# A change to a kernel

A Trainium2 kernel in raw Bass for eight cores. Each change is traced through the code before it is run; then its result is given, and at the end why.

## The inputs

From the reference program:

~~~python
kernel_name = 'mk_seq_postln_d1_jaxref_1024_e2a92d'
~~~

The reference program's inputs, by name, type and shape, before any split over the cores:

~~~text
L0_attn_x: float32 [1, 16384, 1024]
L0_attn_time_mix_k: float32 [1, 1, 1024]
L0_attn_time_mix_v: float32 [1, 1, 1024]
L0_attn_time_mix_r: float32 [1, 1, 1024]
L0_attn_time_decay: float32 [16, 64]
L0_attn_time_first: float32 [16, 64]
L0_attn_Wk: float32 [1024, 1024]
L0_attn_Wv: float32 [1024, 1024]
L0_attn_Wr: float32 [1024, 1024]
L0_attn_Wo: float32 [1024, 1024]
L0_attn_ln_g: float32 [1024]
L0_attn_ln_b: float32 [1024]
L0_ffn_gate_w: float32 [8, 1024]
L0_ffn_w_up: float32 [8, 2048, 1024]
L0_ffn_w_down: float32 [8, 1024, 2048]
L0_ffn_expert_bias: float32 [8]
~~~

## The kernel

This version passes the check below. Parts that the changes do not touch are left out, as marked.

~~~python
import contextlib
import numpy as np
import concourse.bass as bass
import concourse.mybir as mybir
from concourse.bass_utils import run_bass_kernel_spmd
F32 = mybir.dt.float32
BF16 = mybir.dt.bfloat16
I32 = mybir.dt.int32
U8 = mybir.dt.uint8
AF = mybir.ActivationFunctionType
ALU = mybir.AluOpType
AX = mybir.AxisListType
NCORES = 8
C = 1024
KC = 8
TC = 2048
WARM = 512
TT = 512
NT = 1 + TC // TT
NE = 8
HID = 2048
HC = HID // 128
LN_EPS = 1e-5
NEG = -1e30
NSUB = TC // 128
# ... lines 26 to 46 stand in the diff
class Signal:
    def __init__(self, sem, known):
        self.sem = sem
# ... lines 50 to 52 left out
    def up(self, *event, step=1):
        self.n += step
        self.found[event] = self.n
        return self.sem, step
    def at(self, *event):
        return self.known[event] if self.known is not None else 1
# ... lines 59 to 73 stand in the diff
    xr_d = nc.dram_tensor("xr", [TC, C], F32, kind="ExternalInput").ap()
    wk_d = nc.dram_tensor("wk", [128, KC * C], F32, kind="ExternalInput").ap()
# ... lines 76 to 87 stand in the diff
        def sb(name, shape, dt):
            return st.enter_context(nc.sbuf_tensor(name, shape, dt))
        W8 = sb("W8", [128, NSLOT * QE * 2], U8)
        XTN = KC * (TT + 1)
        F8 = sb("F8", [128, 4 * XTN + 6 * 8192 + 4096], U8)
        CONST = sb("CONST", [128, CSTW], F32)
        CONSTB = sb("CONSTB", [128, 384], BF16)
# ... lines 95 to 99 left out
        PRE = sb("PRE", [128, 32], BF16)
        CUM = sb("CUM", [128, NE], BF16)
        BOTH = sb("BOTH", [128, 32], BF16)
# ... lines 103 to 105 left out
        DI2 = sb("DI2", [128, NSUB], I32)
        PI1 = sb("PI1", [128, NSUB], I32)
        PI2 = sb("PI2", [128, NSUB], I32)
# ... lines 109 to 119 stand in the diff
            return CONST[:, lo + a:(hi if b is None else lo + b)]
        TRI = CONSTB[:, 0:128]
        ONEB = CONSTB[:, 128:256]
        IDB = CONSTB[:, 256:384]
        IDF = c("ident")
        SL = 2 * QE
        SLOT = [W8[:, i * SL:(i + 1) * SL].bitcast(BF16) for i in range(NSLOT)]
        WKT, WVT, WRT, WOT = [w.rearrange("p (k m) -> p k m", k=KC) for w in SLOT[0:4]]
        O = W8[:, 4 * SL:4 * SL + 8192].bitcast(BF16).rearrange("p (k t) -> p k t", k=KC)
# ... lines 129 to 135 left out
        GT = W8[:, 6 * SL + 8192:6 * SL + 12288].bitcast(F32).rearrange("p (k t) -> p k t", k=KC)
        WOS = W8[:, 5 * SL:7 * SL].bitcast(F32).rearrange("p (k m) -> p k m", k=KC)
        KB, KV, A, D = [[W8[:, 7 * SL + 4096 * n + 2048 * i:7 * SL + 4096 * n + 2048 * (i + 1)].bitcast(F32)
# ... lines 139 to 142 left out
        CV = F8[:, 4 * XTN + 49152:4 * XTN + 53248].bitcast(F32)
        XG = F8[:, 0:16384].bitcast(BF16).rearrange("p (n c) -> p n c", n=RING)
# ... lines 145 to 151 stand in the diff
        YA = W8[:, 4 * SL:8 * SL].bitcast(BF16).rearrange("p (n c) -> p n c", n=2 * NSUB)
        X1L = F8[:, 0:32768].bitcast(BF16).rearrange("p (n c) -> p n c", n=NSUB)
        OUT = W8[:, 0:4 * SL].bitcast(F32).rearrange("p (n c) -> p n c", n=NSUB)
        U = [st.enter_context(nc.psum_tensor(f"U{i}", [128, 1024], F32)) for i in range(4)]
        P = [U[i // 2][:, (i % 2) * 512:(i % 2) * 512 + 512] for i in range(8)]
        PB = [p.bitcast(BF16) for p in P]
        sg = {s: Signal(st.enter_context(nc.semaphore(s)), known and known[s]) for s in SIGNALS}
        sem = {s: st.enter_context(nc.semaphore(s)) for s in LOADS}
        wsem = [st.enter_context(nc.semaphore(f"w{i}")) for i in range(NSLOT)]
        gsem = [st.enter_context(nc.semaphore(f"rows{s}")) for s in range(RING)]
        ysem = [sem["d_y0"], sem["d_y1"], sem["d_y2"]]
        tsem = [st.enter_context(nc.semaphore(f"ya{i}")) for i in range(NSUB)]
        xrsem = [sem["d_xr0"], sem["d_xr1"], sem["d_xr2"], sem["d_xr3"]]
        def up(name, *event):
            return sg[name].up(*event)
        V, S, T_, G, SY = nc.vector, nc.scalar, nc.tensor, nc.gpsimd, nc.sync
        blk = st.enter_context(nc.Block())
        LAST = NT - 1
        @blk.tensor
        def _(eng):
            def wait(name, *event):
                eng.wait_ge(sg[name].sem, sg[name].at(*event))
            def project(bank, w, x, mc):
                for kc in range(KC):
                    ins = T_.matmul(P[bank], w[:, kc, mc * 128:(mc + 1) * 128], x[:, kc, :],
                                    start=(kc == 0), stop=(kc == KC - 1))
                return ins
            def gate_round(t, m, bank):
                j, half = divmod(m, 2)
# ... lines 181 to 254 left out
            def out_proj(t):
                if t == 1:
                    wait("v_wo", KC - 1)
                for j in range(4):
                    if j >= 2:
                        wait("v_z", t, j - 2)
                    for n in range(2):
                        for kc in range(KC):
                            ins = T_.matmul(P[2 + 2 * (j % 2) + n], O[:, kc, j * 128:(j + 1) * 128],
# ... lines 264 to 269 left out
            for n in range(2):
                T_.matmul(P[4 + n], ONES, ACCG[:, n * 512:(n + 1) * 512], start=True, stop=True)
                ins = T_.matmul(P[6 + n], ONES, ACCB[:, n * 512:(n + 1) * 512],
# ... lines 273 to 292 left out
            logits(LAST, 3)
            rank(LAST)
# ... lines 295 to 365 stand in the diff
                eng.wait_ge(sg[name].sem, sg[name].at(*event))
            def mix(t, kc, name, dst, tm):
# ... lines 368 to 442 left out
                V.tensor_tensor(MSQ, MEAN, MEAN, ALU.mult).then_inc(*up("v_st", t, "sq"))
                wait("v_st", t, "sq")
                V.tensor_tensor(VAR, VAR, MSQ, ALU.subtract).then_inc(*up("v_st", t, "var"))
# ... lines 446 to 458 left out
                V.tensor_scalar(mean, s_, 1.0 / C, None, ALU.mult).then_inc(*up("v_ln", t, j, "m"))
                wait("a_sq", t, j)
                wait("v_ln", t, j, "m")
                V.tensor_tensor(sq, mean, mean, ALU.mult).then_inc(*up("v_ln", t, j, "sq"))
# ... lines 463 to 465 left out
                V.tensor_tensor(var, var, sq, ALU.subtract).then_inc(*up("v_ln", t, j, "v"))
# ... lines 467 to 482 left out
                V.tensor_reduce(M1, by_e(src), AX.X, ALU.max).then_inc(*up("v_mask", t, n, "max"))
# ... lines 484 to 489 left out
                V.tensor_reduce(F1, by_e(PR), AX.X, ALU.max).then_inc(*up("v_mask", t, n, "first"))
# ... lines 491 to 508 left out
                V.tensor_copy(PRE[:, 0:8], CUM[:, :]).then_inc(*up("v_mask", t, "p0"))
# ... lines 510 to 520 left out
                    V.tensor_tensor(TM, m[:, q:q + 32], SC, ALU.mult).then_inc(*up("v_mask", t, "w", i))
# ... lines 522 to 525 left out
            def places(t):
                q = (t - 1) * 32
                wait("p_rank", t)
                V.tensor_tensor(DD, U[3][:, 512 + 64:512 + 96], c("ebase"), ALU.add
                                ).then_inc(*up("v_dst", t, "d"))
                wait("v_dst", t, "d")
                for i, (m, d, di, tmp) in enumerate(((MASK1, D1, DI1, TM), (MASK2, D2, DI2, TN))):
                    V.tensor_tensor(tmp, m[:, q:q + 32], DD, ALU.mult).then_inc(*up("v_dst", t, "m", i))
                    wait("v_dst", t, "m", i)
                    V.tensor_reduce(d[:, 4 * t - 4:4 * t], by_e(tmp), AX.X, ALU.add
                                    ).then_inc(*up("v_dst", t, "s", i))
                    wait("v_dst", t, "s", i)
                    V.tensor_copy(di[:, 4 * t - 4:4 * t], d[:, 4 * t - 4:4 * t]
                                  ).then_inc(*up("v_dst", t, "i", i))
# ... lines 540 to 567 left out
                if t > 1:
                    masks(t - 1)
# ... lines 570 to 674 stand in the diff
                    wait("v_fin", a, name, "x")
# ... lines 676 to 746 stand in the diff
                return LASTS[:, k * NSUB + i:k * NSUB + i + 1]
            def sum_a(i):
                eng.wait_ge(tsem[i], 32)
# ... lines 750 to 785 left out
        def _(eng):
            def wait(name, *event):
                eng.wait_ge(sg[name].sem, sg[name].at(*event))
# ... lines 789 to 818 left out
            def square(t, j):
                wait("v_z", t, j)
                if t > 1:
                    eng.wait_ge(sem["d_x1"], 16 * 4 * (t - 1))
                S.activation(X1B[:, j, :], ZX[:, j, :], AF.Square, accum_out=small(1, j)
                             ).then_inc(*up("a_sq", t, j))
                wait("v_ln", t, j, "v")
                S.activation(small(4, j), small(3, j), AF.Sqrt).then_inc(*up("a_root", t, j))
# ... lines 827 to 860 left out
                normal(t, 3)
            for m in range(8):
# ... lines 863 to 889 stand in the diff
                if i < NSUB:
                    wait("v_z2", i)
                    S.activation(JUNK[:, 1024 * (i % 2):1024 * (i % 2) + 1024], OUT[:, i, :], AF.Square,
                                 accum_out=col(1, i)).then_inc(*up("a_ss", i))
# ... lines 894 to 900 left out
        def _(eng):
            def wait(name, *event):
                eng.wait_ge(sg[name].sem, sg[name].at(*event))
# ... lines 904 to 919 left out
            def scatter(t):
                if t == 1:
                    eng.wait_ge(sem["d_pad"], 16)
                for j in range(4):
                    n = 4 * t - 4 + j
                    for i, di in enumerate((DI1, DI2)):
                        wait("v_dst", t, "i", i)
# ... lines 927 to 949 stand in the diff
            G.memset(TOK[:, :], 0.0).then_inc(*up("g_one"))
            G.dma_start(CONSTB[:, :], cstb_d).then_inc(sem["d_cstb"], 16)
            G.dma_start(WKT, wk_d.rearrange("p (k m) -> p k m", k=KC)).then_inc(sem["d_wk"], 16)
            G.dma_start(WVT, wv_d.rearrange("p (k m) -> p k m", k=KC)).then_inc(sem["d_wv"], 16)
            for kc in range(KC):
                delta(0, kc)
            G.dma_start(WRT, wr_d.rearrange("p (k m) -> p k m", k=KC)).then_inc(sem["d_wr"], 16)
# ... lines 957 to 974 stand in the diff
            load(0, 1)
            load(0, 2)
            load(0, 3)
# ... lines 978 to 994 stand in the diff
            for i in range(NSUB):
                for k, pi in enumerate((PI1, PI2)):
# ... lines 997 to 1002 left out
        def _(eng):
            def wait(name, *event):
                eng.wait_ge(sg[name].sem, sg[name].at(*event))
# ... lines 1006 to 1020 left out
            for t in range(1, NT):
# ... lines 1022 to 1031 left out
                for j in range(4):
                    wait("a_x1b", t, j)
                    r = (t - 1) * TT + j * 128
                    SY.dma_start(x1_d[r:r + 128, :], X1B[:, j, :]
                                 ).then_inc(sem["d_x1"], 16)
            eng.wait_ge(sem["d_pad"], 16)
# ... lines 1038 to 1046 stand in the diff
            eng.wait_ge(sem["d_out"], 16 * NSUB)
            for i in range(3):
                eng.wait_ge(ysem[i], 16 * len(range(i, NBLK, 3)))
    return nc, {s: sg[s].found for s in SIGNALS}
def build_nc():
    _, counts = build_once(None)
# ... lines 1053 to 1060 left out
def kernel(L0_attn_x, L0_attn_time_mix_k, L0_attn_time_mix_v, L0_attn_time_mix_r,
# ... lines 1062 to 1065 left out
    def put(name, value):
        lo, hi = CST[name]
        cst[:, lo:hi] = value
    def vec(v):
        return np.asarray(v, np.float32).reshape(KC, 128).T
    cst = np.zeros((128, CSTW), np.float32)
# ... lines 1072 to 1080 left out
    put("ident", np.eye(128, dtype=np.float32))
    put("eb", np.tile(np.asarray(L0_ffn_expert_bias, np.float32).reshape(1, NE), (1, 4)))
    put("pri", np.tile(NE - np.arange(NE), 4)[None, :])
# ... lines 1084 to 1096 stand in the diff
    def chunks(w):
        r, n = w.shape
        return np.ascontiguousarray(w.reshape(r // 128, 128, n).transpose(1, 0, 2).reshape(128, -1))
    def square(w):
        return chunks(np.asarray(w, np.float32).T)
    up = np.asarray(L0_ffn_w_up, np.float32).transpose(0, 2, 1)
    down = np.asarray(L0_ffn_w_down, np.float32).transpose(0, 2, 1)
# ... lines 1104 to 1113 stand in the diff
        lo = core * TC - (WARM + 1)
        hi = (core + 1) * TC
        xs = np.zeros((WARM + 1 + TC, C), np.float32)
# ... lines 1117 to 1127 left out
~~~

## The check

Each version is built for the chip and then run in the instruction-level simulator with its race detector on. The run must end, and the outputs must be finite and agree with the reference within bounds. A version can fail by a data race, a semaphore race, a deadlock, NaN or inf, wrong values, a read of memory that it has not written, or a refusal by the build. The simulator fills memory that was never written with NaN and refuses most reads of bytes that still belong to an earlier tile.

## Change 1, to the kernel above

~~~diff
--- before.py
+++ after.py
@@ -26,21 +26,23 @@
 QE = 8192
 NSLOT = 8
 RING = 8
-TILES = (4, 4, 3, 2, 2, 2, 2, 1)
-WIDTH = (4, 4, 4, 4, 4, 3, 3, 4)
-for _i in range(NE):
-    assert TILES[_i] * WIDTH[_i] * 128 >= min(TC, 2 * TC // (_i + 1))
-LIST = [(_i, _t) for _i in range(NE) for _t in range(TILES[_i])]
-NLIST = len(LIST)
-FIRST = [sum(WIDTH[_i] for _i, _ in LIST[:_n]) for _n in range(NLIST + 1)]
-NBLK = FIRST[NLIST]
-FIRST_OF = [FIRST[LIST.index((_i, 0))] for _i in range(NE)]
+KINDS = {4: 4, 2: 8, 1: 8}
+BASE = {4: 0, 2: 16, 1: 32}
+TABLE = {4: 0, 2: 4, 1: 12}
+NBLK = 40
+ORDER = [(w, k) for r in range(4) for w, k in ((4, r), (1, 2 * r), (2, 2 * r), (1, 2 * r + 1), (2, 2 * r + 1))]
+NLIST = len(ORDER)
+WIDTH = [w for w, _ in ORDER]
+FIRST = [sum(WIDTH[:_n]) for _n in range(NLIST + 1)]
+PLACE = [BASE[w] + w * k for w, k in ORDER]
+COLUMN = [TABLE[w] + k for w, k in ORDER]
+assert FIRST[NLIST] == NBLK
 CST = {}
 _n = 0
 for _name, _w in (("tmk", 8), ("tmv", 8), ("tmr", 8), ("td", 8), ("tf", 8), ("g", 8), ("b", 8),
                   ("gate", 64), ("ident", 128), ("eb", 32), ("pri", 32), ("ebase", 32),
-                  ("token", 16), ("k128", 16), ("before", 64), ("iota", 16), ("ktiles", 32),
-                  ("wrow", 16), ("prow1", 1), ("width", 8), ("yfirst", 8), ("e2k", 8)):
+                  ("token", 16), ("k128", 16), ("k512", 4), ("lt", 64), ("eq", 8), ("j", 1),
+                  ("iota1", 40), ("erow", 128), ("wrow", 8), ("e2k", 8)):
     CST[_name] = (_n, _n + _w)
     _n += _w
 CSTW = _n
@@ -59,15 +61,15 @@
 def view(t, first, *dims, partitions=128):
     return bass.AP(t, first, [[t.shape[1], partitions], *[list(d) for d in dims]])
 SIGNALS = ("p_k", "p_v", "p_r", "p_stat", "p_wo", "p_round", "p_logit", "p_rank", "p_setup", "p_count",
-           "p_up", "p_dn", "p_xt", "p_yt",
+           "p_up", "p_dn", "p_xt",
            "a_dec", "a_k", "a_osq", "a_cvec", "a_sq", "a_root", "a_x1b", "a_x1", "a_gt", "a_score",
            "a_relu", "a_xt", "a_ss", "a_sd", "a_out",
            "v_tm", "v_mixk", "v_mixv", "v_mixr", "v_kv", "v_scan", "v_state", "v_wkv", "v_o", "v_acc",
-           "v_wo", "v_st", "v_z", "v_ln", "v_mask", "v_pre", "v_dst", "v_tab", "v_fin", "v_h", "v_y", "v_yb",
+           "v_wo", "v_st", "v_z", "v_ln", "v_mask", "v_pre", "v_dst", "v_tab", "v_fin", "v_h", "v_yb",
            "v_z1", "v_z2", "v_nm", "v_set",
            "g_d", "g_x", "g_one")
 LOADS = ("d_cst", "d_cstb", "d_pad", "d_tok", "d_wk", "d_wv", "d_wr", "d_wo", "d_x", "d_x1", "d_sc",
-         "d_xr0", "d_xr1", "d_xr2", "d_xr3", "d_x1in", "d_out", "d_y0", "d_y1", "d_y2")
+         "d_xr0", "d_xr1", "d_xr2", "d_xr3", "d_wb", "d_x1in", "d_out", "d_y0", "d_y1", "d_y2")
 def build_once(known):
     nc = bass.Bass("TRN2", target_bir_lowering=False)
     xt_d = nc.dram_tensor("xt", [NT, 128, KC * (TT + 1)], F32, kind="ExternalInput").ap()
@@ -76,12 +78,13 @@
     wv_d = nc.dram_tensor("wv", [128, KC * C], F32, kind="ExternalInput").ap()
     wr_d = nc.dram_tensor("wr", [128, KC * C], F32, kind="ExternalInput").ap()
     wo_d = nc.dram_tensor("wo", [128, KC * C], F32, kind="ExternalInput").ap()
-    wx_d = nc.dram_tensor("wx", [NE * 16 * 128, QE // 4], F32, kind="ExternalInput").ap()
+    wx_d = nc.dram_tensor("wx", [NE * 8 * 128, QE // 2], F32, kind="ExternalInput").ap()
     cst_d = nc.dram_tensor("cst", [128, CSTW], F32, kind="ExternalInput").ap()
     cstb_d = nc.dram_tensor("cstb", [128, 384], F32, kind="ExternalInput").ap()
     out_d = nc.dram_tensor("out", [TC, C], F32, kind="ExternalOutput").ap()
     tok_d = nc.dram_tensor("tok", [NE * TC, 1], F32, kind="Internal").ap()
     x1_d = nc.dram_tensor("x1", [TC, C], BF16, kind="Internal").ap()
+    wb_d = nc.dram_tensor("wb", [NE * 8 * 128, QE // 2], BF16, kind="Internal").ap()
     y_d = nc.dram_tensor("y", [NBLK * 128, C], BF16, kind="Internal").ap()
     st = contextlib.ExitStack()
     with st:
@@ -109,11 +112,11 @@
         WW1 = sb("WW1", [128, NSUB], F32)
         WW2 = sb("WW2", [128, NSUB], F32)
         RT = sb("RT", [128, 320], F32)
-        EX = sb("EX", [128, 96], F32)
+        EX = sb("EX", [128, 112], F32)
         TOK = sb("TOK", [128, 128], F32)
-        ONEHOT = sb("ONEHOT", [128, 128], F32)
-        IDX = sb("IDX", [128, 128], I32)
-        WIDX = sb("WIDX", [128, 128], I32)
+        ONEHOT = sb("ONEHOT", [128, NBLK], F32)
+        IDX = sb("IDX", [128, NBLK], I32)
+        WIDX = sb("WIDX", [128, 8 * NLIST], I32)
         LASTS = sb("LASTS", [128, 6 * NSUB], F32)
         def c(name, a=0, b=None):
             lo, hi = CST[name]
@@ -145,7 +148,6 @@
         XTT = [F8[:, 16384 + 8192 * i:24576 + 8192 * i].bitcast(BF16).rearrange("p (k t) -> p k t", k=KC)
                for i in range(2)]
         HT = F8[:, 32768:49152].bitcast(BF16).rearrange("p (k t) -> p k t", k=HC)
-        YT = F8[:, 49152:57344].bitcast(BF16).rearrange("p (k t) -> p k t", k=KC)
         RE = [F8[:, 57344 + 1024 * i:58368 + 1024 * i].bitcast(BF16) for i in range(2)]
         YB = [F8[:, 59392 + 2048 * i:61440 + 2048 * i].bitcast(BF16) for i in range(3)]
         JUNK = HT.rearrange("p k t -> p (k t)")
@@ -295,71 +297,59 @@
             T_.matmul(P[6][:, 0:8], ONEB, CUM[:, :], start=True, stop=True
                       ).then_inc(*up("p_count", 0))
             wait("v_tab", "hot")
+            T_.matmul(P[6][:, 16:16 + NBLK], c("erow"), ONEHOT[:, :], start=True, stop=True
+                      ).then_inc(*up("p_count", 1))
             eng.wait_ge(sem["d_tok"], 16)
-            T_.matmul(P[6][:, 64:192], TOK[:, :], ONEHOT[:, :], start=True, stop=True
-                      ).then_inc(*up("p_count", 1))
-            def rows_t(blk, n, b):
+            T_.matmul(P[0][:, 64:64 + NBLK], TOK[:, :], ONEHOT[:, :], start=True, stop=True
+                      ).then_inc(*up("p_count", 2))
+            def rows_t(blk):
                 eng.wait_ge(gsem[blk % RING], 16 * (blk // RING + 1))
                 if blk >= 2:
                     wait("a_xt", blk - 2)
                 for k in range(KC):
-                    ins = T_.transpose(PB[4 + blk % 2][:, k * 128:(k + 1) * 128],
+                    ins = T_.transpose(PB[2 + blk % 2][:, k * 128:(k + 1) * 128],
                                        XG[:, blk % RING, k * 128:(k + 1) * 128], IDB)
                 ins.then_inc(*up("p_xt", blk))
-            def results_t(blk, n, b):
-                wait("v_y", n, KC - 1)
+            def weights(n, quarter):
+                eng.wait_ge(wsem[4 * (n % 2) + quarter], 32 * (n // 2 + 1))
+                return SLOT[4 * (n % 2) + quarter]
+            def up_group(n):
+                cols = 128 * WIDTH[n]
+                wait("a_xt", FIRST[n + 1] - 1)
+                for hb in range(HC):
+                    if hb % 8 == 0:
+                        w = weights(n, hb // 8).rearrange("p (k m) -> p k m", k=KC)
+                    if hb >= 2:
+                        wait("a_relu", n, hb - 2)
+                    elif n > 0:
+                        wait("a_relu", n - 1, HC - 2 + hb)
+                    for k in range(KC):
+                        ins = T_.matmul(P[hb % 2][:, 0:cols], w[:, k, (hb % 8) * 128:(hb % 8 + 1) * 128],
+                                        XTT[n % 2][:, k, 0:cols], start=(k == 0), stop=(k == KC - 1))
+                    ins.then_inc(*up("p_up", n, hb))
+            def down_block(n, b):
+                blk = FIRST[n] + b
                 if blk >= 2:
                     wait("v_yb", blk - 2)
-                for k in range(KC):
-                    ins = T_.transpose(PB[6 + blk % 2][:, k * 128:(k + 1) * 128],
-                                       YT[:, k, b * 128:(b + 1) * 128], IDB)
-                ins.then_inc(*up("p_yt", blk))
-            def weights(i, quarter):
-                q = 4 * i + quarter
-                eng.wait_ge(wsem[q % NSLOT], 64 * (q // NSLOT + 1))
-            def up_tile(n):
-                i, t = LIST[n]
-                cols = 128 * WIDTH[i]
-                wait("a_xt", FIRST[n + 1] - 1)
-                for hb in range(HC):
-                    if t == 0 and hb % 8 == 0:
-                        weights(i, hb // 8)
-                    w = SLOT[(4 * i + hb // 8) % NSLOT].rearrange("p (k m) -> p k m", k=KC)
-                    if hb >= 4:
-                        wait("a_relu", n, hb - 4)
-                    elif n > 0:
-                        wait("v_y", n - 1, 4 + hb)
-                    for k in range(KC):
-                        ins = T_.matmul(P[hb % 4][:, 0:cols], w[:, k, (hb % 8) * 128:(hb % 8 + 1) * 128],
-                                        XTT[n % 2][:, k, 0:cols], start=(k == 0), stop=(k == KC - 1))
-                    ins.then_inc(*up("p_up", n, hb))
-            def down_tile(n):
-                i, t = LIST[n]
-                cols = 128 * WIDTH[i]
-                wait("v_h", n, HC - 1)
-                for db in range(KC):
-                    if t == 0 and db % 4 == 0:
-                        weights(i, 2 + db // 4)
-                    w = SLOT[(4 * i + 2 + db // 4) % NSLOT].rearrange("p (k m) -> p k m", k=HC)
-                    if db >= 4:
-                        wait("v_y", n, db - 4)
+                for half in range(2):
+                    w = weights(n, 2 + half).rearrange("p (k m) -> p k m", k=HC)
                     for k in range(HC):
-                        ins = T_.matmul(P[db % 4][:, 0:cols], w[:, k, (db % 4) * 128:(db % 4 + 1) * 128],
-                                        HT[:, k, 0:cols], start=(k == 0), stop=(k == HC - 1))
-                    ins.then_inc(*up("p_dn", n, db))
+                        ins = T_.matmul(P[4 + 2 * (blk % 2) + half], HT[:, k, b * 128:(b + 1) * 128],
+                                        w[:, k, :], start=(k == 0), stop=(k == HC - 1))
+                    ins.then_inc(*up("p_dn", n, b, half))
             wait("v_tab", "idx")
-            for b in range(WIDTH[0]):
-                rows_t(b, 0, b)
+            for blk in range(WIDTH[0]):
+                rows_t(blk)
             for n in range(NLIST):
-                up_tile(n)
-                for b in range(4):
-                    if n > 0 and FIRST[n - 1] + b < FIRST[n]:
-                        results_t(FIRST[n - 1] + b, n - 1, b)
-                    if n + 1 < NLIST and FIRST[n + 1] + b < FIRST[n + 2]:
-                        rows_t(FIRST[n + 1] + b, n + 1, b)
-                down_tile(n)
-            for b in range(WIDTH[-1]):
-                results_t(FIRST[NLIST - 1] + b, NLIST - 1, b)
+                up_group(n)
+                for b in range(WIDTH[n]):
+                    if n + 1 < NLIST:
+                        for r in range(WIDTH[n + 1]):
+                            if r * WIDTH[n] // WIDTH[n + 1] == b:
+                                rows_t(FIRST[n + 1] + r)
+                    if b == 0:
+                        wait("v_h", n, HC - 1)
+                    down_block(n, b)
         @blk.vector
         def _(eng):
             def wait(name, *event):
@@ -570,105 +560,95 @@
             places(LAST - 1)
             masks(LAST)
             wait("v_pre", LAST)
-            def e8(first, inner):
-                return view(EX, first, [0, 8], [1, 8]) if inner else view(EX, first, [1, 8], [0, 8])
-            def k8(name, inner):
-                return view(CONST, CST[name][0], [0, 8], [1, 8]) if inner else \
-                    view(CONST, CST[name][0], [1, 8], [0, 8])
-            ROWS, PLACE, WHO, SROWS, BLKS, PER, PER128, EPER = range(0, 64, 8)
-            X8 = view(RT, 0, [8, 8], [1, 8])
-            Y8 = view(RT, 64, [8, 8], [1, 8])
-            OH = view(RT, 128, [8, 8], [1, 8])
+            ROWS, FOURS, TWOS, ONE_S, C4, D2_, D1_, REST, BLKS, KTWO, KONE, SEL = (
+                0, 8, 16, 24, 32, 40, 48, 56, 64, 72, 73, 80)
+            def ex(first, n=8):
+                return EX[:, first:first + n]
             wait("p_count", 0)
-            V.tensor_copy(EX[:, 0:8], P[6][:, 0:8]).then_inc(*up("v_tab", "n"))
+            V.tensor_copy(ex(ROWS), P[6][:, 0:8]).then_inc(*up("v_tab", "n"))
             wait("v_tab", "n")
-            V.tensor_tensor(X8, e8(ROWS, True), e8(ROWS, False), ALU.is_equal
-                            ).then_inc(*up("v_tab", "same"))
-            V.tensor_tensor(Y8, e8(ROWS, True), e8(ROWS, False), ALU.is_gt
-                            ).then_inc(*up("v_tab", "more"))
-            wait("v_tab", "same")
-            V.tensor_tensor(RT[:, 0:64], RT[:, 0:64], c("before"), ALU.mult
-                            ).then_inc(*up("v_tab", "first"))
-            wait("v_tab", "first")
-            V.tensor_tensor(RT[:, 0:64], RT[:, 0:64], RT[:, 64:128], ALU.add
-                            ).then_inc(*up("v_tab", "ahead"))
-            wait("v_tab", "ahead")
-            V.tensor_reduce(EX[:, 8:16], X8, AX.X, ALU.add).then_inc(*up("v_tab", "place"))
-            wait("v_tab", "place")
-            V.tensor_tensor(OH, e8(PLACE, True), k8("iota", False), ALU.is_equal
-                            ).then_inc(*up("v_tab", "oh"))
-            wait("v_tab", "oh")
-            V.tensor_tensor(X8, OH, k8("iota", True), ALU.mult).then_inc(*up("v_tab", "who8"))
-            V.tensor_tensor(Y8, OH, e8(ROWS, True), ALU.mult).then_inc(*up("v_tab", "rows8"))
-            wait("v_tab", "who8")
-            V.tensor_reduce(EX[:, 16:24], X8, AX.X, ALU.add).then_inc(*up("v_tab", "who"))
-            wait("v_tab", "who")
-            V.scalar_tensor_tensor(view(WIDX, 0, [16, 8], [1, 16]), view(EX, WHO, [1, 8], [0, 16]),
-                                   2048.0, view(CONST, CST["wrow"][0], [0, 8], [1, 16]),
-                                   ALU.mult, ALU.add).then_inc(*up("v_tab", "widx"))
-            places(LAST)
-            wait("v_tab", "rows8")
-            V.tensor_reduce(EX[:, 24:32], Y8, AX.X, ALU.add).then_inc(*up("v_tab", "srows"))
-            wait("v_tab", "srows")
-            K16 = view(RT, 192, [16, 8], [1, 16])
-            V.tensor_tensor(K16, view(EX, SROWS, [1, 8], [0, 16]),
+            K16, K4 = view(RT, 192, [16, 8], [1, 16]), view(RT, 0, [4, 8], [1, 4])
+            V.tensor_tensor(K16, view(EX, ROWS, [1, 8], [0, 16]),
                             view(CONST, CST["k128"][0], [0, 8], [1, 16]), ALU.is_gt
                             ).then_inc(*up("v_tab", "over"))
+            V.tensor_tensor(K4, view(EX, ROWS, [1, 8], [0, 4]),
+                            view(CONST, CST["k512"][0], [0, 8], [1, 4]), ALU.is_gt
+                            ).then_inc(*up("v_tab", "over4"))
             wait("v_tab", "over")
-            V.tensor_reduce(EX[:, 32:40], K16, AX.X, ALU.add).then_inc(*up("v_tab", "blks"))
-            wait("v_tab", "blks")
-            V.tensor_tensor(view(RT, 0, [4, 8], [1, 4]), view(EX, BLKS, [1, 8], [0, 4]),
-                            view(CONST, CST["ktiles"][0], [4, 8], [1, 4]), ALU.is_gt
-                            ).then_inc(*up("v_tab", "full"))
-            wait("v_tab", "full")
-            V.tensor_reduce(EX[:, 40:48], view(RT, 0, [4, 8], [1, 4]), AX.X, ALU.add
-                            ).then_inc(*up("v_tab", "per"))
-            wait("v_tab", "per")
-            TB = view(RT, 32, [4, 8], [1, 4])
-            V.tensor_tensor(TB, view(EX, PER, [1, 8], [0, 4]),
-                            view(CONST, CST["iota"][0], [0, 8], [1, 4]), ALU.mult
-                            ).then_inc(*up("v_tab", "tb"))
-            V.tensor_tensor(view(RT, 64, [4, 32], [1, 4]), view(CONST, CST["iota"][0], [0, 32], [1, 4]),
-                            view(EX, PER, [1, 8], [0, 16]), ALU.is_lt).then_inc(*up("v_tab", "in"))
-            wait("v_tab", "tb")
-            JB = RT[:, 192:320]
-            V.tensor_tensor(view(RT, 192, [4, 32], [1, 4]), view(RT, 32, [1, 32], [0, 4]),
-                            view(CONST, CST["iota"][0], [0, 32], [1, 4]), ALU.add
-                            ).then_inc(*up("v_tab", "jb"))
-            wait("v_tab", "jb")
-            V.tensor_tensor(ONEHOT[:, :], JB, view(EX, BLKS, [1, 8], [0, 16]), ALU.is_lt
-                            ).then_inc(*up("v_tab", "left"))
-            V.scalar_tensor_tensor(JB, view(EX, WHO, [1, 8], [0, 16]), 16.0, JB, ALU.mult, ALU.add
-                                   ).then_inc(*up("v_tab", "m"))
-            wait("v_tab", "m")
-            wait("v_tab", "in")
-            V.scalar_tensor_tensor(JB, JB, 1.0, RT[:, 64:192], ALU.add, ALU.mult
-                                   ).then_inc(*up("v_tab", "m1"))
-            wait("v_tab", "left")
-            wait("v_tab", "m1")
-            V.tensor_tensor(JB, JB, ONEHOT[:, :], ALU.mult).then_inc(*up("v_tab", "m2"))
-            wait("v_tab", "m2")
-            V.tensor_scalar(ONEHOT[:, :], JB, c("prow1"), None, ALU.is_equal
-                            ).then_inc(*up("v_tab", "hot"))
+            V.tensor_reduce(ex(BLKS), K16, AX.X, ALU.add).then_inc(*up("v_tab", "blks"))
+            wait("v_tab", "over4")
+            V.tensor_reduce(ex(FOURS), K4, AX.X, ALU.add).then_inc(*up("v_tab", "fours"))
+            wait("v_tab", "fours")
+            V.scalar_tensor_tensor(ex(REST), ex(FOURS), -4.0, ex(BLKS), ALU.mult, ALU.add
+                                   ).then_inc(*up("v_tab", "rest"))
+            wait("v_tab", "rest")
+            V.tensor_scalar(ex(TWOS), ex(REST), 2.0, None, ALU.is_ge).then_inc(*up("v_tab", "twos"))
+            wait("v_tab", "twos")
+            V.scalar_tensor_tensor(ex(ONE_S), ex(TWOS), -2.0, ex(REST), ALU.mult, ALU.add
+                                   ).then_inc(*up("v_tab", "ones"))
+            wait("v_tab", "ones")
+            for i in range(3):
+                V.tensor_tensor(view(RT, 64 * i, [8, 8], [1, 8]), view(EX, FOURS + 8 * i, [0, 8], [1, 8]),
+                                view(CONST, CST["lt"][0], [8, 8], [1, 8]), ALU.mult
+                                ).then_inc(*up("v_tab", "lt", i))
+            wait("v_tab", "lt", 2)
+            V.tensor_reduce(ex(C4, 24), view(RT, 0, [8, 24], [1, 8]), AX.X, ALU.add
+                            ).then_inc(*up("v_tab", "before"))
+            wait("v_tab", "before")
+            V.tensor_tensor(view(RT, 0, [8, 6], [1, 8]), view(EX, FOURS, [8, 6], [1, 8]),
+                            view(CONST, CST["eq"][0], [0, 6], [1, 8]), ALU.mult
+                            ).then_inc(*up("v_tab", "mine"))
+            V.tensor_tensor(ex(KTWO, 2), view(EX, D2_ + 7, [8, 2]), view(EX, TWOS + 7, [8, 2]), ALU.add
+                            ).then_inc(*up("v_tab", "totals"))
+            wait("v_tab", "mine")
+            V.tensor_reduce(ex(SEL, 6), view(RT, 0, [8, 6], [1, 8]), AX.X, ALU.add
+                            ).then_inc(*up("v_tab", "sel"))
+            F_, G_, H_, C_, DT_, DO_ = [ex(SEL + i, 1) for i in range(6)]
+            L4, JJ, O1, T2, I2, T1, I1, I4, LL = [ex(88 + i, 1) for i in range(9)]
+            wait("v_tab", "sel")
+            V.scalar_tensor_tensor(L4, C_, 4.0, c("j"), ALU.mult, ALU.add).then_inc(*up("v_tab", "l4"))
+            V.scalar_tensor_tensor(JJ, F_, -4.0, c("j"), ALU.mult, ALU.add).then_inc(*up("v_tab", "jj"))
+            wait("v_tab", "l4")
+            V.tensor_scalar(O1, L4, 16.0, ex(KTWO, 1), ALU.is_ge, ALU.mult).then_inc(*up("v_tab", "o1"))
+            wait("v_tab", "jj")
+            V.scalar_tensor_tensor(T2, DT_, 2.0, JJ, ALU.mult, ALU.add).then_inc(*up("v_tab", "t2"))
+            wait("v_tab", "o1")
+            V.scalar_tensor_tensor(L4, O1, 2.0, L4, ALU.mult, ALU.add).then_inc(*up("v_tab", "l4b"))
+            V.scalar_tensor_tensor(T1, G_, -2.0, JJ, ALU.mult, ALU.add).then_inc(*up("v_tab", "t1"))
+            wait("v_tab", "l4b")
+            V.tensor_scalar(O1, L4, 32.0, ex(KONE, 1), ALU.is_ge, ALU.mult).then_inc(*up("v_tab", "o2"))
+            V.tensor_scalar(I4, JJ, 0.0, None, ALU.is_lt).then_inc(*up("v_tab", "i4"))
+            wait("v_tab", "o2")
+            V.scalar_tensor_tensor(L4, O1, 1.0, L4, ALU.add, ALU.add).then_inc(*up("v_tab", "l4c"))
+            wait("v_tab", "t1")
+            V.tensor_scalar(I1, T1, 0.0, H_, ALU.is_equal, ALU.mult).then_inc(*up("v_tab", "i1"))
+            V.tensor_scalar(I2, T1, 0.0, None, ALU.is_lt).then_inc(*up("v_tab", "i2"))
+            wait("v_tab", "i2")
+            V.tensor_tensor(I2, I2, I4, ALU.subtract).then_inc(*up("v_tab", "i2b"))
+            V.scalar_tensor_tensor(I1, DO_, 33.0, I1, ALU.add, ALU.mult).then_inc(*up("v_tab", "w1"))
+            wait("v_tab", "l4c")
+            V.scalar_tensor_tensor(I4, L4, 0.0, I4, ALU.add, ALU.mult).then_inc(*up("v_tab", "w4"))
+            wait("v_tab", "i2b")
+            V.scalar_tensor_tensor(I2, T2, 17.0, I2, ALU.add, ALU.mult).then_inc(*up("v_tab", "w2"))
+            wait("v_tab", "w4")
+            V.tensor_tensor(LL, I1, I4, ALU.add).then_inc(*up("v_tab", "w14"))
+            wait("v_tab", "w14")
+            V.tensor_tensor(LL, LL, I2, ALU.add).then_inc(*up("v_tab", "l"))
+            wait("v_tab", "l")
+            V.tensor_scalar(ONEHOT[:, :], c("iota1"), LL, None, ALU.is_equal).then_inc(*up("v_tab", "hot"))
+            places(LAST)
             wait("p_count", 1)
-            V.tensor_copy(IDX[:, :], P[6][:, 64:192]).then_inc(*up("v_tab", "idx"))
-            P8, PAIR = view(RT, 0, [8, NSUB], [1, 8]), [RT[:, 128 + 16 * i:144 + 16 * i] for i in range(6)]
-            def by_expert(table, first, name):
-                V.tensor_tensor(X8, view(RT, 256, [1, 8], [8, 8]), table, ALU.mult
-                                ).then_inc(*up("v_fin", name, "x"))
-                wait("v_fin", name, "x")
-                V.tensor_reduce(EX[:, first:first + 8], X8, AX.X, ALU.add
-                                ).then_inc(*up("v_fin", name))
-                wait("v_fin", name)
-            def tables():
-                V.tensor_tensor(view(RT, 256, [8, 8], [1, 8]), e8(PLACE, True), k8("iota", False),
-                                ALU.is_equal).then_inc(*up("v_fin", "oh"))
-                wait("v_fin", "oh")
-                by_expert(e8(PER, True), 64, "per")
-                by_expert(k8("width", True), 72, "width")
-                by_expert(k8("yfirst", True), 80, "yfirst")
+            for w, step in ((4, 4), (1, 1), (2, 2)):
+                V.tensor_tensor(view(WIDX, 8 * TABLE[w], [8, KINDS[w]], [1, 8]),
+                                view(U[3], 16 + BASE[w], [step, KINDS[w]], [0, 8]),
+                                view(CONST, CST["wrow"][0], [0, KINDS[w]], [1, 8]), ALU.add
+                                ).then_inc(*up("v_tab", "widx", w))
+            wait("p_count", 2)
+            V.tensor_copy(IDX[:, :], P[0][:, 64:64 + NBLK]).then_inc(*up("v_tab", "idx"))
+            P8 = view(RT, 0, [8, NSUB], [1, 8])
+            PAIR = [RT[:, 128 + 16 * i:144 + 16 * i] for i in range(9)]
             def positions(a, m, d, pi):
-                r, per, wid, first, j, tl = PAIR
+                r, f4, c4, g2, d2, d1, in4, in2, tmp = PAIR
                 def of_pair(dst, table, name):
                     V.tensor_tensor(P8, view(m, 0, [8, NSUB], [1, 8]), table, ALU.mult
                                     ).then_inc(*up("v_fin", a, name, "x"))
@@ -676,71 +656,73 @@
                     V.tensor_reduce(dst, P8, AX.X, ALU.add).then_inc(*up("v_fin", a, name))
                     wait("v_fin", a, name)
                 of_pair(r, view(CONST, CST["e2k"][0], [0, NSUB], [1, 8]), "r")
-                of_pair(per, view(EX, 64, [0, NSUB], [1, 8]), "per")
-                of_pair(wid, view(EX, 72, [0, NSUB], [1, 8]), "wid")
-                of_pair(first, view(EX, 80, [0, NSUB], [1, 8]), "first")
+                of_pair(f4, view(EX, FOURS, [0, NSUB], [1, 8]), "f4")
+                of_pair(c4, view(EX, C4, [0, NSUB], [1, 8]), "c4")
+                of_pair(g2, view(EX, TWOS, [0, NSUB], [1, 8]), "g2")
+                of_pair(d2, view(EX, D2_, [0, NSUB], [1, 8]), "d2")
+                of_pair(d1, view(EX, D1_, [0, NSUB], [1, 8]), "d1")
                 V.tensor_tensor(r, d[:, :], r, ALU.subtract).then_inc(*up("v_fin", a, "rank"))
                 wait("v_fin", a, "rank")
-                V.memset(j, 0.0).then_inc(*up("v_fin", a, "j", 0))
-                for k in range(1, 16):
-                    wait("v_fin", a, "j", k - 1)
-                    V.scalar_tensor_tensor(j, r, 128.0 * k, j, ALU.is_ge, ALU.add
-                                           ).then_inc(*up("v_fin", a, "j", k))
-                wait("v_fin", a, "j", 15)
-                V.tensor_tensor(tl, j, per, ALU.is_ge).then_inc(*up("v_fin", a, "t", 1))
-                for k in (2, 3):
-                    fits = RT[:, 192 + 16 * k:208 + 16 * k]
-                    V.scalar_tensor_tensor(fits, per, float(k), j, ALU.mult, ALU.is_le
-                                           ).then_inc(*up("v_fin", a, "k", k))
-                    wait("v_fin", a, "k", k)
-                    wait("v_fin", a, "t", k - 1)
-                    V.tensor_tensor(tl, tl, fits, ALU.add).then_inc(*up("v_fin", a, "t", k))
-                V.tensor_tensor(wid, wid, per, ALU.subtract).then_inc(*up("v_fin", a, "gap"))
-                wait("v_fin", a, "gap")
-                wait("v_fin", a, "t", 3)
-                V.tensor_tensor(tl, tl, wid, ALU.mult).then_inc(*up("v_fin", a, "skip"))
-                wait("v_fin", a, "skip")
-                V.tensor_tensor(tl, tl, first, ALU.add).then_inc(*up("v_fin", a, "blk"))
-                wait("v_fin", a, "blk")
-                V.scalar_tensor_tensor(pi[:, :], tl, 128.0, r, ALU.mult, ALU.add
-                                       ).then_inc(*up("v_fin", a, "pos"))
+                V.scalar_tensor_tensor(c4, c4, 512.0, r, ALU.mult, ALU.add).then_inc(*up("v_fin", a, "A"))
+                wait("v_fin", a, "A")
+                V.tensor_scalar(tmp, c4, 2048.0, ex(KTWO, 1), ALU.is_ge, ALU.mult
+                                ).then_inc(*up("v_fin", a, "o2"))
+                wait("v_fin", a, "o2")
+                V.scalar_tensor_tensor(c4, tmp, 256.0, c4, ALU.mult, ALU.add).then_inc(*up("v_fin", a, "A2"))
+                wait("v_fin", a, "A2")
+                V.tensor_scalar(tmp, c4, 4096.0, ex(KONE, 1), ALU.is_ge, ALU.mult
+                                ).then_inc(*up("v_fin", a, "o1"))
+                wait("v_fin", a, "o1")
+                V.scalar_tensor_tensor(c4, tmp, 128.0, c4, ALU.mult, ALU.add).then_inc(*up("v_fin", a, "A1"))
+                V.scalar_tensor_tensor(r, f4, -512.0, r, ALU.mult, ALU.add).then_inc(*up("v_fin", a, "x"))
+                wait("v_fin", a, "x")
+                V.tensor_scalar(in4, r, 0.0, None, ALU.is_lt).then_inc(*up("v_fin", a, "in4"))
+                V.scalar_tensor_tensor(d2, d2, 256.0, r, ALU.mult, ALU.add).then_inc(*up("v_fin", a, "two"))
+                V.scalar_tensor_tensor(r, g2, -256.0, r, ALU.mult, ALU.add).then_inc(*up("v_fin", a, "x2"))
+                wait("v_fin", a, "x2")
+                V.tensor_scalar(in2, r, 0.0, None, ALU.is_lt).then_inc(*up("v_fin", a, "in2"))
+                V.scalar_tensor_tensor(d1, d1, 128.0, r, ALU.mult, ALU.add).then_inc(*up("v_fin", a, "one"))
+                wait("v_fin", a, "one")
+                V.tensor_scalar(d1, d1, 4096.0, None, ALU.add).then_inc(*up("v_fin", a, "one2"))
+                wait("v_fin", a, "one2")
+                V.tensor_tensor(in2, in2, in4, ALU.subtract).then_inc(*up("v_fin", a, "in2b"))
+                V.scalar_tensor_tensor(d2, d2, 2048.0, d1, ALU.add, ALU.subtract
+                                       ).then_inc(*up("v_fin", a, "two2"))
+                V.tensor_tensor(c4, c4, d1, ALU.subtract).then_inc(*up("v_fin", a, "four2"))
+                wait("v_fin", a, "four2")
+                V.tensor_tensor(d2, d2, in2, ALU.mult).then_inc(*up("v_fin", a, "two3"))
+                V.tensor_tensor(c4, c4, in4, ALU.mult).then_inc(*up("v_fin", a, "four3"))
+                wait("v_fin", a, "two3")
+                V.tensor_tensor(d1, d1, d2, ALU.add).then_inc(*up("v_fin", a, "sum"))
+                wait("v_fin", a, "sum")
+                V.tensor_tensor(pi[:, :], d1, c4, ALU.add).then_inc(*up("v_fin", a, "pos"))
                 wait("v_fin", a, "pos")
             def squares(n):
+                cols = 128 * WIDTH[n]
                 for hb in range(HC):
                     wait("a_relu", n, hb)
                     if n > 0 and hb == 0:
-                        wait("p_dn", n - 1, KC - 1)
-                    V.tensor_tensor(HT[:, hb, :], RE[hb % 2], RE[hb % 2], ALU.mult
+                        wait("p_dn", n - 1, WIDTH[n - 1] - 1, 1)
+                    V.tensor_tensor(HT[:, hb, 0:cols], RE[hb % 2][:, 0:cols], RE[hb % 2][:, 0:cols], ALU.mult
                                     ).then_inc(*up("v_h", n, hb))
-            def results(n):
-                for db in range(KC):
-                    wait("p_dn", n, db)
-                    if n > 0 and db == 0:
-                        wait("p_yt", FIRST[n] - 1)
-                    V.tensor_copy(YT[:, db, :], P[db % 4]).then_inc(*up("v_y", n, db))
-            def rows_out(blk):
-                wait("p_yt", blk)
+            def rows_out(n, b):
+                blk = FIRST[n] + b
+                wait("p_dn", n, b, 1)
                 if blk >= 3:
                     eng.wait_ge(ysem[blk % 3], 16 * (blk // 3))
-                V.tensor_copy(YB[blk % 3], PB[6 + blk % 2][:, 0:1024]).then_inc(*up("v_yb", blk))
+                V.tensor_copy(YB[blk % 3], U[2 + blk % 2][:, :]).then_inc(*up("v_yb", blk))
             for n in range(NLIST):
                 squares(n)
-                if n > 0:
-                    for blk in range(FIRST[n - 1], FIRST[n]):
-                        rows_out(blk)
-                results(n)
-                if n == 2:
-                    tables()
-                if n == 4:
+                for b in range(WIDTH[n]):
+                    rows_out(n, b)
+                if n == 5:
                     positions("a", MASK1, D1, PI1)
-                if n == 6:
+                if n == 10:
                     positions("b", MASK2, D2, PI2)
-                if n == 8:
+                if n == 15:
                     for i, ww in enumerate((WW1, WW2)):
                         V.tensor_tensor(ww[:, :], ww[:, :], ww[:, :], ALU.mult
                                         ).then_inc(*up("v_fin", "w2", i))
-            for blk in range(FIRST[NLIST - 1], NBLK):
-                rows_out(blk)
             wait("v_fin", "w2", 1)
             eng.wait_ge(sem["d_x1in"], 16)
             def col(k, i):
@@ -863,27 +845,30 @@
                 gate_copy(LAST, m, (0, 1, 6)[m % 3])
             score(LAST)
             def relu(n, hb):
+                cols = 128 * WIDTH[n]
                 wait("p_up", n, hb)
                 if hb >= 2:
                     wait("v_h", n, hb - 2)
                 elif n > 0:
                     wait("v_h", n - 1, HC - 2 + hb)
-                S.activation(RE[hb % 2], P[hb % 4], AF.Relu).then_inc(*up("a_relu", n, hb))
-            def rows_t(blk, n, b):
+                S.activation(RE[hb % 2][:, 0:cols], P[hb % 2][:, 0:cols], AF.Relu
+                             ).then_inc(*up("a_relu", n, hb))
+            def rows_t(n, b):
+                blk = FIRST[n] + b
                 wait("p_xt", blk)
                 if n >= 2 and b == 0:
                     wait("p_up", n - 2, HC - 1)
                 S.activation(XTT[n % 2][:, :, b * 128:(b + 1) * 128],
-                             PB[4 + blk % 2].rearrange("p (k t) -> p k t", k=KC), AF.Copy
+                             PB[2 + blk % 2].rearrange("p (k t) -> p k t", k=KC), AF.Copy
                              ).then_inc(*up("a_xt", blk))
             for b in range(WIDTH[0]):
-                rows_t(b, 0, b)
+                rows_t(0, b)
             for n in range(NLIST):
                 for hb in range(HC):
                     relu(n, hb)
                 if n + 1 < NLIST:
-                    for b in range(WIDTH[LIST[n + 1][0]]):
-                        rows_t(FIRST[n + 1] + b, n + 1, b)
+                    for b in range(WIDTH[n + 1]):
+                        rows_t(n + 1, b)
             def col(k, i):
                 return LASTS[:, k * NSUB + i:k * NSUB + i + 1]
             for i in range(NSUB + 1):
@@ -927,23 +912,25 @@
                         G.indirect_dma_start(tok_d, bass.IndirectOffsetOnAxis(di[:, n:n + 1], 0),
                                              c("token", n, n + 1), None
                                              ).then_inc(sem["d_sc"], 16)
-            def load(i, quarter):
-                q = 4 * i + quarter
-                if i >= 2:
-                    n = LIST.index((i - 2, TILES[i - 2] - 1))
-                    wait(*(("p_up", n, 7), ("p_up", n, 15), ("p_dn", n, 3), ("p_dn", n, 7))[quarter])
-                for k in range(4):
-                    col = 16 * i + 4 * quarter + k
-                    G.indirect_dma_start(SLOT[q % NSLOT][:, k * 2048:(k + 1) * 2048], None, wx_d,
+            def convert(i):
+                G.dma_start(wb_d[256 * i:256 * i + 256, :], wx_d[256 * i:256 * i + 256, :]
+                            ).then_inc(sem["d_wb"], 16)
+            def load(n, quarter):
+                q = 4 * (n % 2) + quarter
+                if n >= 2:
+                    wait(*(("p_up", n - 2, 7), ("p_up", n - 2, 15), ("p_dn", n - 2, WIDTH[n - 2] - 1, 0),
+                           ("p_dn", n - 2, WIDTH[n - 2] - 1, 1))[quarter])
+                for k in range(2):
+                    col = 8 * COLUMN[n] + 2 * quarter + k
+                    G.indirect_dma_start(SLOT[q][:, k * 4096:(k + 1) * 4096], None, wb_d,
                                          bass.IndirectOffsetOnAxis(WIDX[:, col:col + 1], 0)
-                                         ).then_inc(wsem[q % NSLOT], 16)
+                                         ).then_inc(wsem[q], 16)
             def gather(n):
-                i, t = LIST[n]
-                for b in range(WIDTH[i]):
+                for b in range(WIDTH[n]):
                     blk = FIRST[n] + b
                     if blk >= RING:
                         wait("p_xt", blk - RING)
-                    col = 16 * i + 4 * t + b
+                    col = PLACE[n] + b
                     G.indirect_dma_start(XG[:, blk % RING, :], None, x1_d,
                                          bass.IndirectOffsetOnAxis(IDX[:, col:col + 1], 0)
                                          ).then_inc(gsem[blk % RING], 16)
@@ -957,18 +944,20 @@
             for kc in range(KC):
                 delta(1, kc)
             for t in range(1, NT):
-                if t + 1 < NT:
-                    for kc in range(KC):
+                for kc in range(KC):
+                    if t + 1 < NT:
                         delta(t + 1, kc)
+                    convert(8 * (t - 1) + kc)
                 if t > 2:
                     scatter(t - 2)
                 for j in range(4):
                     residual(t, j)
             scatter(LAST - 1)
-            wait("v_tab", "widx")
+            scatter(LAST)
+            wait("v_tab", "widx", 2)
             wait("p_wo", LAST, 3)
+            eng.wait_ge(sem["d_wb"], 16 * 32)
             load(0, 0)
-            scatter(LAST)
             wait("v_tab", "idx")
             eng.wait_ge(sem["d_x1"], 16 * 16)
             gather(0)
@@ -978,17 +967,14 @@
             gather(1)
             for quarter in range(4):
                 load(1, quarter)
-            for n in range(NLIST):
-                if n + 2 < NLIST:
-                    gather(n + 2)
-                i, t = LIST[n]
-                if t == TILES[i] - 1 and i + 2 < NE:
-                    for quarter in range(4):
-                        load(i + 2, quarter)
+            for n in range(2, NLIST):
+                gather(n)
+                for quarter in range(4):
+                    load(n, quarter)
             wait("p_xt", NBLK - 1)
             wait("p_up", NLIST - 1, HC - 1)
             G.dma_start(X1L, x1_d.rearrange("(n p) c -> p n c", p=128)).then_inc(sem["d_x1in"], 16)
-            wait("p_dn", NLIST - 1, KC - 1)
+            wait("p_dn", NLIST - 1, WIDTH[-1] - 1, 1)
             wait("v_fin", "b", "pos")
             for i in range(3):
                 eng.wait_ge(ysem[i], 16 * len(range(i, NBLK, 3)))
@@ -1038,9 +1024,12 @@
             eng.wait_ge(sem["d_sc"], 16 * 32)
             SY.dma_start(TOK[:, :], tok_d.rearrange("(p n) o -> p (n o)", p=128)
                          ).then_inc(sem["d_tok"], 16)
-            for blk in range(NBLK):
-                wait("v_yb", blk)
-                SY.dma_start(y_d[blk * 128:(blk + 1) * 128, :], YB[blk % 3]).then_inc(ysem[blk % 3], 16)
+            for n in range(NLIST):
+                for b in range(WIDTH[n]):
+                    blk, place = FIRST[n] + b, PLACE[n] + b
+                    wait("v_yb", blk)
+                    SY.dma_start(y_d[place * 128:(place + 1) * 128, :], YB[blk % 3]
+                                 ).then_inc(ysem[blk % 3], 16)
             for i in range(NSUB):
                 wait("a_out", i)
                 SY.dma_start(out_d[i * 128:(i + 1) * 128, :], OUT[:, i, :]).then_inc(sem["d_out"], 16)
@@ -1084,13 +1073,13 @@
     put("ebase", np.tile(TC * np.arange(NE), 4)[None, :])
     put("token", 128 * np.arange(NSUB)[None, :] + np.arange(128)[:, None])
     put("k128", 128 * np.arange(16)[None, :])
-    put("before", np.tril(np.ones((NE, NE)), -1).reshape(1, -1))
-    put("iota", np.arange(16)[None, :])
-    put("ktiles", (np.arange(4)[None, :] * np.array(TILES)[:, None]).reshape(1, -1))
-    put("wrow", 128 * np.arange(16)[None, :] + np.arange(128)[:, None])
-    put("prow1", 1 + np.arange(128)[:, None])
-    put("width", np.array(WIDTH)[None, :])
-    put("yfirst", np.array(FIRST_OF)[None, :])
+    put("k512", 128 * (4 * np.arange(1, 5) - 1)[None, :])
+    put("lt", np.tril(np.ones((NE, NE)), -1).reshape(1, -1))
+    put("eq", np.repeat(np.eye(NE), 16, axis=0))
+    put("j", np.tile(np.arange(16), NE)[:, None])
+    put("iota1", 1 + np.arange(NBLK)[None, :])
+    put("erow", np.repeat(8 * 128 * np.arange(NE), 16)[:, None])
+    put("wrow", 128 * np.arange(8)[None, :] + np.arange(128)[:, None])
     put("e2k", TC * np.arange(NE)[None, :])
     cstb = np.concatenate([np.triu(np.ones((128, 128)), 1), np.ones((128, 128)), np.eye(128)],
                           axis=1).astype(np.float32)
@@ -1104,10 +1093,11 @@
     quarters = []
     for e in range(NE):
         for part in (up[e][:, 0:1024], up[e][:, 1024:2048], down[e][:, 0:512], down[e][:, 512:1024]):
-            quarters.append(chunks(part).reshape(128, 4, QE // 4).transpose(1, 0, 2))
+            quarters.append(chunks(part).reshape(128, 2, QE // 2).transpose(1, 0, 2))
     shared = {
         "wk": square(L0_attn_Wk), "wv": square(L0_attn_Wv), "wr": square(L0_attn_Wr),
-        "wo": square(L0_attn_Wo), "wx": np.stack(quarters).reshape(NE * 16 * 128, QE // 4), "cst": cst, "cstb": cstb,
+        "wo": square(L0_attn_Wo), "wx": np.stack(quarters).reshape(NE * 8 * 128, QE // 2),
+        "cst": cst, "cstb": cstb,
     }
     in_maps = []
     for core in range(NCORES):
~~~

### Trace

1. Hunks in order.
- Constants: slots of width 4 (4 of them), 2 (8) and 1 (8), NBLK = 40; the CST table is rebuilt.
- Signals: `p_yt` and `v_y` go, `d_wb` comes.
- DRAM: `wx_d` reshaped, new bf16 `wb_d`.
- SBUF: EX 112, ONEHOT and IDX 40, WIDX 160; `YT` goes.
- Tensor: two count matmuls (P[6] columns 16:56, P[0] columns 64:104); transposes in banks 2/3, up in 0/1, down in 4 to 7.
- Vector: new table algebra, `positions`, `squares`, `rows_out`.
- Scalar: `relu`, `rows_t`.
- GpSimd: `convert`, `load`, `gather`, issue order.
- Sync: y stores go to `PLACE`. Host: constants and weight layout.

2. Space. CST loses 153 columns (`before` through the old `e2k`) and gains 261, so +432 B. EX is +64 B, WIDX +128 B, ONEHOT and IDX together −704 B. The net is −80 B, so space closes.

3. Do the counts decompose correctly? `k512` holds 384, 896, 1408, 1920, so rows > 384 means at least 4 blocks, and FOURS = floor(BLKS/4). REST is 0 to 3, TWOS = REST ≥ 2, ONES = REST − 2·TWOS. For rows = 900: BLKS 8, FOURS 2, REST 0. Prefixes: `lt` is strictly lower, products fill RT 0:192, and one reduce fills EX 32:56, which is C4, D2_, D1_. `mine` takes six groups from EX 8:56 in the order F, G, H, C, DT, DO. The totals read D2_[7], D1_[7] plus TWOS[7], ONES[7].

4. Can more than four fours overflow? L4 = 4C + j; at 16 or above it gains 2·KTWO, at 32 or above KONE. Excess fours therefore follow the used twos in steps of two, then the used ones. Eight experts with 4096 pairs need at most 39 blocks, and fewer than 40 fit. A width-2 slot never mixes experts, because L4 and 2·KTWO are even there. With F = 5 in total and KTWO = 3, the fifth four sits at 22..25, two whole slots. Twos start at 17 and ones at 33, one-based like `iota1`; `l4c` adds the 1 for fours. A block past BLKS gets LL = 0 and matches nothing.

5. Are the table's reads after writes waited for? `o1` waits `l4`; `l4b` waits `o1`; `o2` waits `l4b`; `l4c` waits `o2`. KTWO is covered since `totals` precedes `sel` on one counter. `i2b` waits `i2`, which counts past `i4`. `w14` waits `w4`, past `w1`; `l` waits `w14`, past `w2`. `w4` overwrites I4 after `i2b` reads it with no wait between them: this is a write after an earlier read on one queue. The PSUM page of the Trainium skill gives VectorE's queue as strict FIFO, and the VectorE page has the next op start only after the pipe drains, its stale-read warning covering a read after a write. The read of I4 comes first in that FIFO, so this likely closes.

6. Index matmuls. `erow[p,m]` = 1024·(p//16), so P[6][m, 16+col] = 1024·e. WIDX adds 128·(2·quarter+k) + m, matching the host's 8 pieces of 128 rows per expert. The views read U[3] from 16, 32 (step 2) and 48; the last is 16+32+7 = 55, inside the written 16:56. Columns 8·COLUMN run to 159 of 160. An empty column yields row 0, which is finite and never consulted. TOK times ONEHOT gives tokens in IDX, indexed by PLACE+b, at most 39.

7. Bank conflicts around these? Vector reads P[6] 0:8 before `hot`, and the second matmul waits `hot`. `places(LAST)` reads P[7], another bank. P[0] was last read by the gate copies, which precede score, logits, masks and thus `hot`. Tensor waits `v_tab idx` before any transpose, and that count lies after the three WIDX reads of U[3]. Banks 6 and 7 are therefore free before down block 1.

8. Deadlock at the moved scatter? Vector: `hot`, `places(LAST)`, `p_count 1`, WIDX, `p_count 2`. GpSimd: `scatter(LAST)` waits only on `v_dst`, then waits `widx`. Sync loads TOK after 32 scatters; Tensor then makes `p_count 2`. `p_count 1` precedes the `d_tok` wait. No cycle.

9. Conversion. t = 1..4, kc = 0..7 gives 0..31, each 256 rows, 8192 in all. The transfer casts, which the DMA page allows only from GpSimd, its issuer here. Loads wait for 16·32 = 512, the full total, so no partial count can satisfy it.

10. Weight slots. Two loads raise `wsem` by 32; the use waits 32·(n//2+1). n = 0 uses slots 0..3 at 32, n = 2 at 64, n = 19 slots 4..7 at 320. Reloading waits p_up(n−2, 7), p_up(n−2, 15) and the final block's p_dn halves 0 and 1. The repeated waits in `down_block` precede those events.

11. Pipeline, by hand. Widths repeat 4,1,2,1,2. During n = 0, b = 0, block 4 is transposed; n = 1 does blocks 5 and 6; n = 4 does two per b for n = 5. Each waits a_xt(blk−2), which frees bank 2 or 3. Scalar makes these after relu(n), whose inputs are all issued, and at b = 0 `v_h` comes after the transposes, so it proceeds. gather(n+1) follows load(n,3), which waits only for n−2. Block 10 waits p_xt 2 for its XG slot. Up banks 0/1 wait a_relu two back, across tiles as 14 and 15.

12. Down. For even blocks banks 4/5 = U[2], for odd 6/7 = U[3]; blk waits `v_yb` blk−2. Stationary HT is 128 by 128, moving w[:,k,:] is 512 columns, one bank each. `rows_out` waits half 1, which follows half 0, and copies 1024 columns across two banks; the advanced page allows a multi-bank PSUM read. HT is rewritten only after p_dn(n−1, last, 1), and only columns below `cols` are read.

13. `positions`. PAIR ends at 128+144 = 272 of 320. The result is d1 + (d2−d1)·in2 + (c4−d1)·in4, with bases 2048 and 4096 matching steps 3 and 4. `pos` waits `sum`, past `four3`; `four2` covers `in2b` and `two2`. Sync stores at PLACE·128, covering all 40 blocks.

14. End. X1L waits the last p_xt and p_up; YA over slots 4..7 waits the last p_dn and all y stores. JUNK over HT follows `v_z2`, after Vector's last `rows_out`.

15. Every examined access but the overwrite of I4 in step 5 has an ordering line. The riskiest new one is the PSUM read for WIDX against later down writes in bank 6, closed by Tensor's `wait("v_tab", "idx")`. The forecast is a pass, with residual risk in unprinted lines.

Verdict before the run: it passes the check (chance of passing: 86 in 100).

### Result

The version passed the check. It also gave the right result on a Trainium2 chip.

## Why change 1 passed

A near version failed with a data race:

~~~text
PsumBankConflict: PSUM bank conflict (core 0): PE WRITE(U3) and the earlier DVE READ(U3) both use PSUM bank 6, partitions 0-31, and nothing orders them: the earlier instruction is DVE instruction #607 and engine PE is only synchronized with DVE instructions through #604.
Prior Instruction I-8022 : DVE TensorTensor out=[dt.int32@WIDX_set+32:[[160, 128], [1, 64]]] in=[dt.float32@U3_set+32:[[1024, 128], [2, 8], [0, 8]], dt.float32@CONST_set+621:[[637, 128], [0, 8], [1, 8]]] op=AluOpType.add  update:S[v_tab]++1
[cut]
~~~

From that version to this one:

~~~diff
--- before.py
+++ after.py
@@ -301,5 +301,5 @@
                       ).then_inc(*up("p_count", 1))
             eng.wait_ge(sem["d_tok"], 16)
-            T_.matmul(P[6][:, 64:64 + NBLK], TOK[:, :], ONEHOT[:, :], start=True, stop=True
+            T_.matmul(P[0][:, 64:64 + NBLK], TOK[:, :], ONEHOT[:, :], start=True, stop=True
                       ).then_inc(*up("p_count", 2))
             def rows_t(blk):
@@ -645,5 +645,5 @@
                                 ).then_inc(*up("v_tab", "widx", w))
             wait("p_count", 2)
-            V.tensor_copy(IDX[:, :], P[6][:, 64:64 + NBLK]).then_inc(*up("v_tab", "idx"))
+            V.tensor_copy(IDX[:, :], P[0][:, 64:64 + NBLK]).then_inc(*up("v_tab", "idx"))
             P8 = view(RT, 0, [8, NSUB], [1, 8])
             PAIR = [RT[:, 128 + 16 * i:144 + 16 * i] for i in range(9)]
~~~

The easiest place to break was PSUM bank 6 while the index tables are made. Vector reads it three times for `WIDX` (`view(U[3], 16 + BASE[w], ...)`, where `U[3]` columns 0:512 are `P[6]`). Meanwhile Tensor goes from the `erow` matmul to `eng.wait_ge(sem["d_tok"], 16)` and then the token matmul. That wait orders Tensor after `places(LAST)`, through the scatters and Sync's `TOK` load, but not after the `WIDX` reads.

The near version wrote the token product into `P[6][:, 64:64 + NBLK]`. The message names a PE write to U3, which by the diff is this one, and DVE #607, the width-2 `WIDX` add (`WIDX_set+32`, `U3_set+32`), with PE synchronized only through #604. The columns are disjoint, but the PSUM page's rule is bank and quadrant, not address; the message says the same.

Here the product goes to `P[0][:, 64:64 + NBLK]` and Vector copies it from there. Tensor's next write to bank 6 comes in `down_block`, after `wait("v_tab", "idx")`, an event issued after all three reads. The same wait keeps `up_group` off bank 0 until the copy to `IDX` is done.

The trace in hindsight. The forecast was right. Step 7 decided it: it clears bank 0 for the token product and finds bank 6 untouched by later Tensor writes until `idx`. It does not spell out that the token matmul itself runs unordered beside the `WIDX` reads, so that only its bank keeps them apart; step 15 names just the later down writes.

Step 5 overstates one ground: the VectorE page adds that a next op which is not held starts before the pipe has drained, so the drain does not always separate the read of I4 from its overwrite. The order of the queue is what is left of that argument; no wait orders the overwrite after the read. Step 7's order of gate copies, score, logits and masks rests on left-out lines, as does part of step 14. The pass shows no report on either in the simulator; the separate chip run gave the right result.

To carry over. When a change adds a matmul beside Vector reads of a PSUM bank, check by bank and quadrant, not columns, that the matmul's waits cover the last of those reads or that it writes another bank.
